# One transformer layer: causal self-attention, cross-attention and a quantised feed-forward projection

A Trainium2 kernel in raw Bass, and a series of changes to it. Each change is traced through the code, then its result is given.

The kernel runs two phases, each a block with one instruction stream per engine, eight fixed PSUM banks and hand-placed counting semaphores. `self_attention` sends 32 units, eight head pairs times four batches, through a software pipeline: TensorE makes projections, row maxima scores, shifted scores, sums and weighted values, ScalarE evacuates and exponentiates, VectorE reduces maxima and normalises, and GpSimd zeroes future keys and adds up partial sums. Each row's negated maximum is transposed into bank 7 (`su`), copied to `shift` and added to the scores by a matmul with `ones_r`; the same bank later takes the softmax sums. `rest_of_layer` loops twice over two batches for the output projection, cross-attention, quantised feed-forward and three layer norms. Within a block, engines hand over through waits on counts that completing instructions post.

## The inputs

The reference program's inputs, by name, type and shape:

~~~text
x: float32 [4, 512, 128]
ctx_1024: float32 [4, 77, 128]
L0_attn_Wq: float32 [16, 128, 64]
L0_attn_Wk: float32 [16, 128, 64]
L0_attn_Wv: float32 [16, 128, 64]
L0_attn_bq: float32 [16, 64]
L0_attn_bk: float32 [16, 64]
L0_attn_bv: float32 [16, 64]
L0_attn_Wo: float32 [1024, 128]
L0_attn_bo: float32 [128]
L0_xattn_Wq: float32 [128, 128]
L0_xattn_Wk: float32 [128, 128]
L0_xattn_Wv: float32 [128, 128]
L0_xattn_Wo: float32 [128, 128]
L0_ffn_kernel: bfloat16 [128, 128]
L0_ffn_input_scale: float32 [1]
L0_ffn_kernel_scale: float32 [1]
L0_ffn_bias: bfloat16 [128]
~~~

## The kernel

This version passes the check below.

~~~python
import numpy as np
import concourse.bass as bass
from concourse import mybir
from contextlib import ExitStack
B, S, E = 4, 512, 128
H, D = 16, 64
T = 128
NT = S // T
PAIRS = H // 2
UNITS = PAIRS * B
HALF = [slice(0, D), slice(D, 2 * D)]
def self_attention(nc, banks, attn_t, xT, w_qkv, b_qk, causal, ident_f, later, later_in):
    f32, f32r, bf16 = mybir.dt.float32, mybir.dt.float32r, mybir.dt.bfloat16
    ALU, ACT, AX = mybir.AluOpType, mybir.ActivationFunctionType, mybir.AxisListType
    ctx = ExitStack()
    with ctx:
        sb = lambda name, shape, dt=f32: ctx.enter_context(nc.sbuf_tensor(name, shape, dt))
        sem = lambda name: ctx.enter_context(nc.semaphore(name))
        x_t = sb("x_t", [128, B * S])
        x_hi = sb("x_hi", [128, B * S], f32r)
        x_lo = sb("x_lo", [128, B * S], f32r)
        w_all = sb("w_all", [128, PAIRS, 3, 2 * D])
        w_hi = sb("w_hi", [128, PAIRS, 2, 2 * D], f32r)
        w_lo = sb("w_lo", [128, PAIRS, 2, 2 * D], f32r)
        bias_qk = sb("bias_qk", [128, 2, PAIRS])
        neg_mask = sb("neg_mask", [128, S])
        unused = sb("unused", [128, 2, NT, S], bf16)
        ident_r = sb("ident_r", [128, 128])
        ones64 = sb("ones64", [128, D])
        ones_r = sb("ones_r", [128, 128], f32r)
        q_hi, q_lo, k_hi, k_lo = (sb(n, [128, 2, S], f32r) for n in ("q_hi", "q_lo", "k_hi", "k_lo"))
        v_nat = sb("v_nat", [128, 4, NT, 2 * D])
        neg_max = sb("neg_max", [128, 2, NT, 128])
        shift = sb("shift", [128, 2, S], f32r)
        probs = sb("probs", [128, 2, 2560])
        p_sum = sb("p_sum", [128, 2, 2, S - T])
        ln_sum = sb("ln_sum", [128, S])
        r_near = sb("r_near", [128, S])
        r_neg = sb("r_neg", [128, S])
        st = banks[:, 0:2, :]
        mx = banks[:, 2:4, :]
        aux = [banks[:, 4, :], banks[:, 5, :]]
        o_ps = banks[:, 6, :]
        su = banks[:, 7, :]
        x_in = [sem(f"x_in{b}") for b in range(B)]
        w_in, w_rest_in, const_in = sem("w_in"), sem("w_rest_in"), sem("const_in")
        x_hi_out, x_lo_out, w_hi_out, w_lo_out, filled = (
            sem("x_hi_out"), sem("x_lo_out"), sem("w_hi_out"), sem("w_lo_out"), sem("filled"))
        q_done, k_done, v_done, rows_done = sem("q_done"), sem("k_done"), sem("v_done"), sem("rows_done")
        max_done, st_done, o_done, sum_done = sem("max_done"), sem("st_done"), sem("o_done"), sem("sum_done")
        qh_out, kh_out, v_out, rows_out, exp_out = (
            sem("qh_out"), sem("kh_out"), sem("v_out"), sem("rows_out"), sem("exp_out"))
        ln_out, near_out = sem("ln_out"), sem("near_out")
        ql_out, kl_out, max_out, err_out, neg_out, o_out = (
            sem("ql_out"), sem("kl_out"), sem("max_out"), sem("err_out"), sem("neg_out"), sem("o_out"))
        masked, added, summed = sem("masked"), sem("added"), sem("summed")
        CONSTS = 16 * 3
        AT, STEP = (0, 1024, 1792, 1792 + 256), (512, 384, 384, 384)
        GROUPS = (((0, 0),), ((1, 0),), ((2, 0), (3, 256)))
        FILLS = (((3, 0),), ((2, 0),), ((1, 0), (0, 256)))
        def has(v):
            return 0 <= v < UNITS
        def place(v):
            return v // PAIRS, v % PAIRS
        def p_of(v, j, h, lo, hi):
            at = AT[j] + h * STEP[j]
            return probs[:, v % 2, at + lo:at + hi]
        block = ctx.enter_context(nc.Block())
        @block.tensor
        def _(pe):
            mm = nc.tensor.matmul
            def maxima(v, k):
                if k == 0:
                    pe.wait_ge(qh_out, v + 1)
                    pe.wait_ge(kh_out, v + 1)
                if v or k:
                    pe.wait_ge(max_out, 3 * v + k)
                for i, at in FILLS[k]:
                    n = (i + 1) * T
                    for h in (0, 1):
                        last = mm(mx[:, h, at:at + n], q_hi[HALF[h], v % 2, i * T:(i + 1) * T], k_hi[HALF[h], v % 2, 0:n],
                                  start=True, stop=True)
                last.then_inc(max_done, 1)
            def scores(v, g):
                par = v % 2
                if g == 0:
                    pe.wait_ge(ql_out, v + 1)
                    pe.wait_ge(kl_out, v + 1)
                if v or g:
                    pe.wait_ge(exp_out, 3 * v + g)
                for j, at in GROUPS[g]:
                    ks, n = slice(j * T, (j + 1) * T), S - j * T
                    for c, (k, q) in enumerate(((k_hi, q_hi), (k_hi, q_lo), (k_lo, q_hi))):
                        for h in (0, 1):
                            mm(st[:, h, at:at + n], k[HALF[h], par, ks], q[HALF[h], par, j * T:S],
                               start=(c == 0), stop=False)
                    if g == 0:
                        pe.wait_ge(rows_out, v + 1)
                    for h in (0, 1):
                        last = mm(st[:, h, at:at + n], ones_r[HALF[h], :], shift[HALF[h], par, j * T:S],
                                  start=False, stop=True)
                last.then_inc(st_done, 1)
            def rows(v):
                pe.wait_ge(max_out, 3 * v + 3)
                if v >= 2:
                    pe.wait_ge(neg_out, v - 1)
                for i in range(NT):
                    last = nc.tensor.transpose(su[:, i * T:(i + 1) * T], neg_max[:, v % 2, i, :], ident_r[:, :])
                last.then_inc(rows_done, 1)
            def sums(v):
                pe.wait_ge(summed, v + 1)
                if v + 1 >= UNITS:
                    pe.wait_ge(neg_out, v)
                for h in (0, 1):
                    mm(su[HALF[h], 0:T], ones64[:, :], p_of(v, 0, h, 0, T), start=True, stop=True)
                for h in (0, 1):
                    last = mm(su[HALF[h], T:S], ones64[:, :], p_sum[:, v % 2, h, :], start=True, stop=True)
                last.then_inc(sum_done, 1)
            def weigh(v, blocks):
                if blocks[0] == 0:
                    pe.wait_ge(masked, 3 * v + 3)
                    pe.wait_ge(v_out, v + 1)
                    if v:
                        pe.wait_ge(o_out, v)
                for j in blocks:
                    for h in (0, 1):
                        last = mm(o_ps[HALF[h], j * T:S], v_nat[:, v % 4, j, HALF[h]], p_of(v, j, h, 0, S - j * T),
                                  start=(j == 0), stop=(j == NT - 1))
                if blocks[-1] == NT - 1:
                    last.then_inc(o_done, 1)
            def values(v):
                b, p = place(v)
                if v:
                    pe.wait_ge(kl_out, v)
                elif v == 0:
                    pe.wait_ge(x_in[0], 16)
                if p == 0 and b:
                    pe.wait_ge(x_in[b], 16)
                for i in range(NT):
                    last = mm(aux[1][:, i * T:(i + 1) * T], x_t[:, b * S + i * T:b * S + (i + 1) * T],
                              w_all[:, p, 2, :], start=True, stop=True)
                last.then_inc(v_done, 1)
            def project(v):
                b, p = place(v)
                xs = slice(b * S, (b + 1) * S)
                if b == 0:
                    pe.wait_ge(w_lo_out, p + 1)
                if p == 0:
                    pe.wait_ge(x_lo_out, b + 1)
                if v:
                    pe.wait_ge(ql_out, v)
                for w, done in ((0, q_done), (1, k_done)):
                    if w == 1:
                        pe.wait_ge(v_out, v + 1)
                    mm(aux[w], w_hi[:, p, w, :], x_hi[:, xs], start=True, stop=False)
                    mm(aux[w], w_hi[:, p, w, :], x_lo[:, xs], start=False, stop=False)
                    mm(aux[w], w_lo[:, p, w, :], x_hi[:, xs], start=False, stop=True).then_inc(done, 1)
            def slot(u):
                if has(u):
                    scores(u, 0)
                if has(u + 1):
                    maxima(u + 1, 0)
                if has(u - 1):
                    sums(u - 1)
                if has(u):
                    scores(u, 1)
                if has(u - 1):
                    weigh(u - 1, (0,))
                if has(u + 1):
                    maxima(u + 1, 1)
                if has(u):
                    scores(u, 2)
                if has(u - 1):
                    weigh(u - 1, (1,))
                if has(u + 2):
                    values(u + 2)
                if has(u + 1):
                    maxima(u + 1, 2)
                if has(u - 1):
                    weigh(u - 1, (2, 3))
                if has(u + 2):
                    project(u + 2)
                if has(u + 1):
                    rows(u + 1)
            pe.wait_ge(w_in, 16)
            pe.wait_ge(const_in, CONSTS)
            pe.wait_ge(filled, 1)
            for u in range(-2, UNITS + 1):
                if u == -1:
                    pe.wait_ge(w_rest_in, 16)
                slot(u)
        @block.scalar
        def _(act):
            act.preload_act_table_set("natural_log_exp_and_others")
            def split_x(b):
                act.wait_ge(x_in[b], 16)
                nc.scalar.copy(x_hi[:, b * S:(b + 1) * S], x_t[:, b * S:(b + 1) * S]).then_inc(x_hi_out, 1)
            def exponentials(v, g):
                act.wait_ge(st_done, 3 * v + g + 1)
                j, n = GROUPS[g][0][0], STEP[g]
                nc.scalar.activation(probs[:, v % 2, AT[j]:AT[j] + 2 * n].rearrange("p (h s) -> p h s", h=2),
                                     st[:, :, 0:n], ACT.Exp, scale=D ** -0.5).then_inc(exp_out, 1)
            def slot(u):
                if has(u):
                    act.wait_ge(rows_done, u + 1)
                    nc.scalar.copy(shift[:, u % 2, :], su).then_inc(rows_out, 1)
                    exponentials(u, 0)
                if has(u - 1):
                    act.wait_ge(sum_done, u)
                    nc.scalar.activation(ln_sum[:, :], su, ACT.Ln).then_inc(ln_out, 1)
                if has(u):
                    exponentials(u, 1)
                if has(u - 1):
                    act.wait_ge(ln_out, u)
                    if u >= 2:
                        act.wait_ge(neg_out, u - 1)
                    nc.scalar.activation(r_near[:, :], ln_sum[:, :], ACT.Exp, scale=-1.0).then_inc(near_out, 1)
                if has(u):
                    exponentials(u, 2)
                if has(u + 2):
                    v = u + 2
                    p = place(v)[1]
                    act.wait_ge(v_done, v + 1)
                    nc.scalar.copy(v_nat[:, v % 4, :, :].rearrange("p i d -> p (i d)"), aux[1]).then_inc(v_out, 1)
                    for w, (done, dst, out) in enumerate(((q_done, q_hi, qh_out), (k_done, k_hi, kh_out))):
                        act.wait_ge(done, v + 1)
                        nc.scalar.activation(dst[:, v % 2, :], aux[w], ACT.Identity,
                                             bias=bias_qk[:, w, p:p + 1]).then_inc(out, 1)
            split_x(0)
            act.wait_ge(const_in, CONSTS)
            for u in range(-2, UNITS + 1):
                slot(u)
                if u % PAIRS == 2 and u // PAIRS + 1 < B:
                    split_x(u // PAIRS + 1)
        @block.vector
        def _(dve):
            V = nc.vector
            def split_x(b):
                dve.wait_ge(x_hi_out, b + 1)
                xs = slice(b * S, (b + 1) * S)
                V.tensor_tensor(x_lo[:, xs], x_t[:, xs], x_hi[:, xs].bitcast(f32), ALU.subtract).then_inc(x_lo_out, 1)
            def maxima(v, k):
                if k == 0 and v >= 2:
                    dve.wait_ge(rows_done, v - 1)
                dve.wait_ge(max_done, 3 * v + k + 1)
                for i, at in FILLS[k]:
                    n = (i + 1) * T
                    for h in (0, 1):
                        last = V.tensor_tensor_reduce(
                            out=unused[:, h, i, 0:n], in0=mx[:, h, at:at + n], in1=neg_mask[:, S - n:S], scale=-1.0,
                            scalar=3.0e38, op0=ALU.add, op1=ALU.min, accum_out=neg_max[:, v % 2, i, h * D:h * D + 1])
                last.then_inc(max_out, 1)
            def low_halves(v):
                p = place(v)[1]
                for w, ready, hi, lo, out in ((0, qh_out, q_hi, q_lo, ql_out), (1, kh_out, k_hi, k_lo, kl_out)):
                    dve.wait_ge(ready, v + 1)
                    V.scalar_tensor_tensor(
                        out=lo[:, v % 2, :], in0=aux[w], scalar=bias_qk[:, w, p:p + 1],
                        in1=hi[:, v % 2, :].bitcast(f32), op0=ALU.add, op1=ALU.subtract).then_inc(out, 1)
            def slot(u):
                if has(u + 1):
                    low_halves(u + 1)
                    maxima(u + 1, 0)
                    maxima(u + 1, 1)
                if has(u - 1):
                    dve.wait_ge(near_out, u)
                    V.tensor_tensor(su, su, r_near[:, :], ALU.mult).then_inc(err_out, 1)
                if has(u + 1):
                    maxima(u + 1, 2)
                if has(u - 1):
                    b, p = place(u - 1)
                    dve.wait_ge(err_out, u)
                    if u >= 2:
                        dve.wait_ge(o_out, u - 1)
                    V.scalar_tensor_tensor(out=r_neg[:, :], in0=su, scalar=2.0, in1=r_near[:, :],
                                           op0=ALU.subtract, op1=ALU.mult).then_inc(neg_out, 1)
                    dve.wait_ge(neg_out, u)
                    dve.wait_ge(o_done, u)
                    V.scalar_tensor_tensor(out=attn_t[:, p, b * S:(b + 1) * S], in0=o_ps, scalar=-1.0,
                                           in1=r_neg[:, :], op0=ALU.mult, op1=ALU.mult).then_inc(o_out, 1)
            split_x(0)
            dve.wait_ge(const_in, CONSTS)
            dve.wait_ge(filled, 1)
            for u in range(-1, UNITS + 1):
                slot(u)
                if u % PAIRS == 2 and u // PAIRS + 1 < B:
                    split_x(u // PAIRS + 1)
        @block.gpsimd
        def _(pool):
            def split_w(p):
                if p == 0:
                    pool.wait_ge(w_in, 16)
                elif p == 1:
                    pool.wait_ge(w_rest_in, 16)
                qk = w_all[:, p, 0:2, :]
                nc.gpsimd.tensor_copy(w_hi[:, p, :, :], qk).then_inc(w_hi_out, 1)
                pool.wait_ge(w_hi_out, p + 1)
                nc.gpsimd.tensor_tensor(w_lo[:, p, :, :], qk, w_hi[:, p, :, :].bitcast(f32),
                                        ALU.subtract).then_inc(w_lo_out, 1)
            def causal(blk, pattern):
                return nc.gpsimd.affine_select(out=blk, in_=blk, compare_op=ALU.is_ge, fill=0.0, base=0,
                                               pattern=pattern + [[1, T]], channel_multiplier=-1)
            def slot(u):
                if u + 3 < PAIRS:
                    split_w(u + 3)
                if not has(u):
                    return
                p, acc = probs[:, u % 2, :], p_sum[:, u % 2, :, :]
                heads = lambda j, lo, hi: p[:, AT[j]:AT[j] + 2 * STEP[j]].rearrange(
                    "p (h s) -> p h s", h=2)[:, :, lo:hi] if j < 3 else p[:, AT[2]:AT[2] + 2 * STEP[2]].rearrange(
                    "p (h s) -> p h s", h=2)[:, :, 256 + lo:256 + hi]
                for j in (0, 1):
                    pool.wait_ge(exp_out, 3 * u + j + 1)
                    causal(heads(j, 0, T), [[0, 2]]).then_inc(masked, 1)
                pool.wait_ge(masked, 3 * u + 2)
                if u >= 2:
                    pool.wait_ge(sum_done, u - 1)
                nc.gpsimd.tensor_tensor(acc[:, :, :], heads(0, T, S), heads(1, 0, S - T), ALU.add).then_inc(added, 1)
                pool.wait_ge(exp_out, 3 * u + 3)
                for j in (2, 3):
                    last = causal(heads(j, 0, T), [[0, 2]])
                last.then_inc(masked, 1)
                pool.wait_ge(masked, 3 * u + 3)
                pool.wait_ge(added, 2 * u + 1)
                nc.gpsimd.tensor_tensor(acc[:, :, T:], acc[:, :, T:], heads(2, 0, 2 * T), ALU.add).then_inc(added, 1)
                pool.wait_ge(added, 2 * u + 2)
                nc.gpsimd.tensor_tensor(acc[:, :, 2 * T:], acc[:, :, 2 * T:], heads(3, 0, T), ALU.add).then_inc(summed, 1)
            split_w(0)
            nc.gpsimd.memset(ones64[:, :], 1.0)
            nc.gpsimd.memset(ones_r[:, :].bitcast(f32), 1.0)
            nc.gpsimd.memset(neg_max[:, :, :, :], 0.0).then_inc(filled, 1)
            for u in range(-2, UNITS):
                slot(u)
        @block.sync
        def _(sp):
            sp.dma_start(w_all[:, 0, :, :], w_qkv[:, 0, :, :]).then_inc(w_in, 16)
            for b in range(B):
                sp.dma_start(x_t[:, b * S:(b + 1) * S], xT[:, b * S:(b + 1) * S]).then_inc(x_in[b], 16)
                if b == 0:
                    sp.dma_start(bias_qk[:, :, :], b_qk).then_inc(const_in, 16)
                    sp.dma_start(neg_mask[:, :], causal).then_inc(const_in, 16)
                    sp.dma_start(ident_r[:, :], ident_f).then_inc(const_in, 16)
                    sp.dma_start(w_all[:, 1:, :, :], w_qkv[:, 1:, :, :]).then_inc(w_rest_in, 16)
            for dst, src in later:
                sp.dma_start(dst, src).then_inc(later_in, 16)
HX, DK = 16, 8
C = 77
F = 128
EPS = 1e-5
def rest_of_layer(nc, banks, attn_t, consts, consts_in, x_nat, out):
    wo_s, bo_s, bv_s, ctx_s, wx_s, hmask, gmask, id_f, id_b, fk_s, sc_s, fb_s = consts
    f32, bf16, i32 = mybir.dt.float32, mybir.dt.bfloat16, mybir.dt.int32
    ALU, ACT, AX = mybir.AluOpType, mybir.ActivationFunctionType, mybir.AxisListType
    ctx = ExitStack()
    with ctx:
        sb = lambda name, shape, dt=f32: ctx.enter_context(nc.sbuf_tensor(name, shape, dt))
        sem = lambda name: ctx.enter_context(nc.semaphore(name))
        two = lambda name, shape, dt=f32: [sb(f"{name}{j}", shape, dt) for j in range(2)]
        bias_y = sb("bias_y", [128, 1])
        fkq = sb("fkq", [128, F], bf16)
        sc_r = sb("sc_r", [128, 2])
        sc_p = sb("sc_p", [128, 1])
        gm_c = sb("gm_c", [C, 4, 32])
        halves = sb("halves", [128, NT])
        k2_s = sb("k2_s", [128, B, C])
        v2_s = sb("v2_s", [C, B, E])
        k_heads = two("k_heads", [128, HX, C])
        v_heads = two("v_heads", [C, 4, 4, 32])
        x_s = sb("x_s", [128, B, NT, E])
        y_out = sb("y_out", [128, B, NT, E])
        y_t = two("y_t", [128, S])
        r_s = two("r_s", [128, NT, E])
        stats = two("stats", [128, NT, 6])
        mv = two("mv", [128, NT, 2])
        var_e = two("var_e", [128, NT])
        rstd = two("rstd", [128, NT])
        xn = two("xn", [128, NT, E])
        q2_t = two("q2_t", [128, S])
        mx = two("mx", [128, HX])
        ex = two("ex", [128, HX, C])
        p_t = sb("p_t", [C, 2, HX, T])
        rs2 = two("rs2", [128, S])
        x_b = two("x_b", [128, S], bf16)
        qv = two("qv", [128, S])
        qm = two("qm", [128, S])
        xq = two("xq", [128, S], bf16)
        xq_t = two("xq_t", [128, S], bf16)
        y_b = two("y_b", [128, S], bf16)
        scores = banks[:, 4:8, 0:4 * C].rearrange("p b (h k) -> p b h k", h=4)
        own = [banks[:, 2, :], banks[:, 3, :]]
        wo_ps = [banks[:, 4, :], banks[:, 5, :]]
        tp = [banks[:, 0, :], banks[:, 1, :]]
        tpb = [banks[:, j, 0:S // 2].bitcast(bf16) for j in range(2)]
        PER = 2 * (3 + 1 + 3 + 1 + 8 + 4)
        TWO_PER_TILE, ACT_PARTS = 2 * 2 * NT, 3 * 2 * NT
        (x_nat_in, kv_done, kv_out, heads_out, wo_done, wo_out, y_done, var_out, rstd_out, norm_out, xt_done,
         xt_out, q2_done, q2_out, sc_done, sc_out, max2_out, exp2_out, pt_done, pt_act_out, pt_dve_out, pv_done, o2_out,
         y2_done, quant_out, xqt_done, xqt_out, y3_done, y3_out, link_done, passed2, ffn_k_out, halves_out) = (
            sem(n + "_x") for n in ("""x_nat_in kv_done kv_out heads_out wo_done wo_out y_done var_out rstd_out
            norm_out xt_done xt_out q2_done q2_out sc_done sc_out max2_out exp2_out pt_done pt_act_out pt_dve_out pv_done
            o2_out y2_done quant_out xqt_done xqt_out y3_done y3_out link_done passed2 ffn_k_out halves_out""").split())
        stored = sem("stored")
        LOADS = 16 * len(consts)
        block = ctx.enter_context(nc.Block())
        @block.sync
        def _(sp):
            sp.dma_start(x_s[:, :, :, :], x_nat).then_inc(x_nat_in, 16)
            with sp.Fori(0, B // 2) as it:
                for j in (0, 1):
                    n = it * 2 + j
                    sp.wait_ge(norm_out, it * 6 + (4 + j + 1))
                    sp.dma_start(out[n, :, :, :], y_out[:, bass.ds(n, 1), :, :].rearrange("p o i e -> p (o i) e")
                                 ).then_inc(stored, 16)
            sp.wait_ge(stored, 16 * B)
        @block.tensor
        def _(pe):
            mm = nc.tensor.matmul
            pe.wait_ge(consts_in, LOADS)
            mm(own[0][:, 0:B * C], wx_s[:, 1, :], ctx_s[:, :, :].rearrange("p b k -> p (b k)"),
               start=True, stop=True).then_inc(kv_done, 1)
            for b in range(B):
                last = mm(own[1][0:C, b * E:(b + 1) * E], ctx_s[:, b, :], wx_s[:, 2, :], start=True, stop=True)
            last.then_inc(kv_done, 1)
            for p in range(PAIRS):
                last = mm(tp[0][:, 0:1], wo_s[:, p, :], bv_s[:, p:p + 1], start=(p == 0), stop=(p == PAIRS - 1))
            last.then_inc(kv_done, 1)
            pe.wait_ge(kv_out, 2)
            def four(dst, lhs, rhs, done, transpose=False):
                for i in range(NT):
                    sl = slice(i * T, (i + 1) * T)
                    if transpose:
                        last = nc.tensor.transpose(dst[:, sl], lhs(i), rhs)
                    else:
                        last = mm(dst[:, sl], lhs(i), rhs, start=True, stop=True)
                last.then_inc(done, 1)
            J = (0, 1)
            def project(it):
                for j in J:
                    for p in range(PAIRS):
                        last = mm(wo_ps[j], wo_s[:, p, :], attn_t[:, p, (it * 2 + j) * S:(it * 2 + j + 1) * S],
                                  start=(p == 0), stop=(p == PAIRS - 1))
                    last.then_inc(wo_done, 1)
            def round(it):
                n = lambda j: it * 2 + (j + 1)
                for j in J:
                    pe.wait_ge(wo_out, n(j))
                    four(own[j], lambda i: y_t[j][:, i * T:(i + 1) * T], id_f[:, :], y_done, True)
                for j in J:
                    pe.wait_ge(norm_out, it * 6 + (j + 1))
                    four(own[j], lambda i: xn[j][:, i, :], id_f[:, :], xt_done, True)
                for j in J:
                    pe.wait_ge(xt_out, n(j))
                    mm(own[j], wx_s[:, 0, :], r_s[j][:, :, :].rearrange("p i e -> p (i e)"),
                       start=True, stop=True).then_inc(q2_done, 1)
                pe.wait_ge(q2_out, n(1))
                pe.wait_ge(heads_out, n(1))
                def score(t):
                    j, i = divmod(t, NT)
                    for g in (0, 1):
                        if t > 0:
                            pe.wait_ge(sc_out, it * TWO_PER_TILE + (2 * t + g - 1))
                        for c in (2 * g, 2 * g + 1):
                            last = mm(banks[:, 4 + c, 0:4 * C], q2_t[j][:, i * T:(i + 1) * T],
                                      k_heads[j][:, 4 * c:4 * c + 4, :].rearrange("p h k -> p (h k)"),
                                      start=True, stop=True)
                        last.then_inc(sc_done, 1)
                def transposes(t, f):
                    for h in range(4):
                        last = nc.tensor.transpose(tp[f % 2][0:C, h * T:(h + 1) * T], ex[t % 2][:, 4 * f + h, :],
                                                   id_f[:, :])
                    last.then_inc(pt_done, 1)
                def weigh(t, part):
                    j, i = divmod(t, NT)
                    for a in range(4):
                        for g in range(4):
                            last = mm(own[part][32 * g:32 * g + 32, i * T:(i + 1) * T],
                                      (gm_c[:, a, :], v_heads[j][:, g, a, :])[part], p_t[:, t % 2, 4 * g + a, :],
                                      start=(a == 0), stop=(a == 3))
                    return last
                score(0)
                for t in range(2 * NT + 1):
                    if t + 1 < 2 * NT:
                        score(t + 1)
                    for part in (0, 1):
                        if t < 2 * NT:
                            if part == 0:
                                pe.wait_ge(exp2_out, it * (2 * NT) + (t + 1))
                            if part == 1 or t > 0:
                                pe.wait_ge(pt_act_out, it * ACT_PARTS + (3 * t - 1 + 2 * part))
                            transposes(t, 2 * part)
                            if part == 1:
                                pe.wait_ge(pt_dve_out, it * (2 * NT) + (t + 1))
                            elif t > 0:
                                pe.wait_ge(pt_act_out, it * ACT_PARTS + 3 * t)
                            transposes(t, 2 * part + 1)
                        if t > 0:
                            if part == 0:
                                pe.wait_ge(pt_act_out, it * ACT_PARTS + 3 * t)
                                pe.wait_ge(pt_dve_out, it * (2 * NT) + t)
                                if t == NT + 1:
                                    pe.wait_ge(o2_out, n(0))
                            last = weigh(t - 1, part)
                            if part == 1:
                                last.then_inc(pv_done, 1)
                for j in J:
                    pe.wait_ge(o2_out, n(1))
                    four(own[j], lambda i: y_t[j][:, i * T:(i + 1) * T], wx_s[:, 3, :], y2_done)
                if it + 1 < B // 2:
                    pe.wait_ge(sc_out, (it + 1) * TWO_PER_TILE)
                    project(it + 1)
                for j in J:
                    pe.wait_ge(quant_out, n(j))
                    four(tpb[j], lambda i: xq[j][:, i * T:(i + 1) * T], id_b[:, :], xqt_done, True)
                for j in J:
                    pe.wait_ge(xqt_out, n(j))
                    pe.wait_ge(ffn_k_out, 1)
                    four(own[j], lambda i: xq_t[j][:, i * T:(i + 1) * T], fkq[:, :], y3_done)
                pe.wait_ge(y3_out, n(1))
            project(0)
            for it in range(B // 2):
                round(it)
        @block.scalar
        def _(act):
            copy = nc.scalar.copy
            act.wait_ge(kv_done, 1)
            copy(k2_s[:, :, :].rearrange("p b k -> p (b k)"), own[0][:, 0:B * C]).then_inc(kv_out, 1)
            act.wait_ge(kv_done, 2)
            copy(v2_s[:, :, :].rearrange("p b e -> p (b e)"), own[1][0:C, :]).then_inc(kv_out, 1)
            act.wait_ge(consts_in, LOADS)
            act.wait_ge(kv_done, 3)
            nc.scalar.activation(bias_y[:, :], tp[0][:, 0:1], ACT.Identity, bias=bo_s[:, 0:1]).then_inc(kv_out, 1)
            act.wait_ge(kv_out, 3)
            with act.Fori(0, B // 2) as it:
                J = (0, 1)
                n = lambda j: it * 2 + (j + 1)
                for j in J:
                    act.wait_ge(wo_done, n(j))
                    nc.scalar.activation(y_t[j][:, :], wo_ps[j], ACT.Identity, bias=bias_y[:, 0:1]).then_inc(wo_out, 1)
                for j in J:
                    act.wait_ge(xt_done, n(j))
                    copy(r_s[j][:, :, :].rearrange("p i e -> p (i e)"), own[j]).then_inc(xt_out, 1)
                for j in J:
                    act.wait_ge(q2_done, n(j))
                    copy(q2_t[j][:, :], own[j]).then_inc(q2_out, 1)
                for t in range(2 * NT):
                    act.wait_ge(sc_out, it * TWO_PER_TILE + (2 * t + 2))
                    nc.scalar.activation(ex[t % 2][:, :, :], ex[t % 2][:, :, :], ACT.Exp,
                                         scale=DK ** -0.5).then_inc(exp2_out, 1)
                    for f in (0, 2, 3):
                        act.wait_ge(pt_done, it * (8 * NT) + (4 * t + f + 1))
                        copy(p_t[:, t % 2, 4 * f:4 * f + 4, :],
                             tp[f % 2][0:C, :].rearrange("p (h s) -> p h s", h=4)).then_inc(pt_act_out, 1)
                for j in J:
                    act.wait_ge(xqt_done, n(j))
                    copy(xq_t[j][:, :], tpb[j]).then_inc(xqt_out, 1)
                for j in J:
                    act.wait_ge(y3_done, n(j))
                    act.wait_ge(ffn_k_out, 1)
                    nc.scalar.activation(y_b[j][:, :], own[j], ACT.Copy, scale=sc_p[:, 0:1]).then_inc(y3_out, 1)
        @block.gpsimd
        def _(pool):
            nc.gpsimd.memset(halves[:, :], -0.5).then_inc(halves_out, 1)
            pool.wait_ge(halves_out, 1)
            with pool.Fori(0, B // 2) as it:
                for l in range(3):
                    for j in (0, 1):
                        c = it * 6 + (2 * l + j + 1)
                        pool.wait_ge(var_out, c)
                        nc.gpsimd.tensor_tensor(rstd[j][:, :], var_e[j][:, :], halves[:, :], ALU.pow).then_inc(rstd_out, 1)
        @block.vector
        def _(dve):
            V = nc.vector
            made = [0, None]
            def link(ins):
                made[0] += 1
                ins.then_inc(link_done, 1)
                dve.wait_ge(link_done, made[0] if made[1] is None else made[1] + made[0])
                dve.sem_inc(passed2, 1)
            def chain(steps, batches=(0, 1)):
                before = [None] * 2
                for step in steps:
                    for j in batches:
                        if before[j] is not None:
                            dve.wait_ge(link_done, before[j] if made[1] is None else made[1] + before[j])
                            dve.sem_inc(passed2, 1)
                        step(j).then_inc(link_done, 1)
                        made[0] += 1
                        before[j] = made[0]
            def rounding(src, scale_r, v, m):
                return (
                    lambda j: V.tensor_scalar(v(j), src(j), scale_r, None, ALU.mult),
                    lambda j: V.tensor_single_scalar(m(j).bitcast(i32), v(j).bitcast(i32), 0x7F800000, ALU.bitwise_and),
                    lambda j: V.tensor_scalar(m(j), m(j), 2.0 ** -6, 1.5 * 2 ** 20, ALU.max, ALU.mult),
                    lambda j: V.tensor_tensor(v(j), v(j), m(j), ALU.add),
                    lambda j: V.tensor_tensor(v(j), v(j), m(j), ALU.subtract),
                    lambda j: V.tensor_tensor(m(j), v(j), v(j), ALU.mult),
                    lambda j: V.tensor_scalar(m(j), m(j), 448.0 ** 2, 3.0e38, ALU.is_gt, ALU.mult),
                    lambda j: V.tensor_scalar(m(j), m(j), 3.0e38, 0.0, ALU.mult, ALU.mult))
            def bn(j):
                for i in range(NT):
                    last = V.bn_stats(out=stats[j][:, i, :], in_=r_s[j][:, i, :])
                return last
            def aggregate(j):
                for i in range(NT):
                    last = V.bn_aggr(out=mv[j][:, i, :], in_=stats[j][:, i, :])
                return last
            def layernorm(*residual):
                chain(residual + (bn, aggregate))
                for j in (0, 1):
                    dve.wait_ge(link_done, made[1] + made[0] - 1 + j)
                    dve.sem_inc(passed2, 1)
                    V.tensor_scalar(var_e[j][:, :], mv[j][:, :, 1], EPS, None, ALU.add).then_inc(var_out, 1)
            dve.wait_ge(consts_in, LOADS)
            V.tensor_copy(gm_c[:, :, :], gmask[0:C, :, :])
            link(V.reciprocal(sc_r[:, :], sc_s[:, :]))
            link(V.tensor_tensor(sc_p[:, :], sc_s[:, 0:1], sc_s[:, 1:2], ALU.mult))
            chain(rounding(lambda j: fk_s[:, :], sc_r[:, 1:2], lambda j: qv[0][:, 0:F], lambda j: qm[0][:, 0:F]), (0,))
            dve.wait_ge(link_done, made[0])
            V.tensor_tensor(fkq[:, :], qv[0][:, 0:F], qm[0][:, 0:F], ALU.add).then_inc(ffn_k_out, 1)
            dve.wait_ge(kv_out, 2)
            dve.wait_ge(x_nat_in, 16)
            base = made[0]
            with dve.Fori(0, B // 2) as it:
                made[0] = base
                made[1] = it * PER
                J = (0, 1)
                n = lambda j: it * 2 + (j + 1)
                flat = lambda t: t[:, :, :].rearrange("p i e -> p (i e)")
                for j in J:
                    b = it * 2 + j
                    V.tensor_tensor(k_heads[j][:, :, :], k2_s[:, bass.ds(b, 1), :].broadcast_to([128, HX, C]),
                                    hmask[:, :].unsqueeze(2).broadcast_to([128, HX, C]), ALU.mult)
                    for g in range(4):
                        last = V.tensor_tensor(
                            v_heads[j][:, g, :, :],
                            v2_s[:, bass.ds(b, 1), 32 * g:32 * g + 32].broadcast_to([C, 4, 32]),
                            gmask[0:C, :, :], ALU.mult)
                    last.then_inc(heads_out, 1)
                def add_heads(j):
                    dve.wait_ge(y_done, n(j))
                    return V.tensor_tensor(flat(r_s[j]), own[j],
                                           x_s[:, bass.ds(it * 2 + j, 1), :, :].rearrange("p o i e -> p (o i e)"), ALU.add)
                layernorm(add_heads)
                for j in J:
                    dve.wait_ge(rstd_out, it * 6 + (j + 1))
                    for i in range(NT):
                        last = V.tensor_scalar(xn[j][:, i, :], r_s[j][:, i, :], mv[j][:, i, 0:1], rstd[j][:, i:i + 1],
                                               ALU.subtract, ALU.mult)
                    last.then_inc(norm_out, 1)
                half = lambda m, g: m[:, 8 * g:8 * g + 8].rearrange("p (b h) -> p b h", b=2)
                def evacuate(t):
                    dve.wait_ge(pt_done, it * (8 * NT) + (4 * t + 2))
                    V.tensor_copy(p_t[:, t % 2, 4:8, :],
                                  tp[1][0:C, :].rearrange("p (h s) -> p h s", h=4)).then_inc(pt_dve_out, 1)
                def normalise(j):
                    dve.wait_ge(pv_done, it * (2 * NT) + NT * (j + 1))
                    link(V.reciprocal(rs2[j][:, :], own[0]))
                    V.tensor_tensor(y_t[j][:, :], own[1], rs2[j][:, :], ALU.mult).then_inc(o2_out, 1)
                for t in range(2 * NT):
                    for g in (0, 1):
                        dve.wait_ge(sc_done, it * TWO_PER_TILE + (2 * t + g + 1))
                        V.tensor_reduce(half(mx[t % 2], g), scores[:, 2 * g:2 * g + 2, :, :],
                                        axis=AX.X, op=ALU.max).then_inc(max2_out, 1)
                    if t > 0:
                        evacuate(t - 1)
                    for g in (0, 1):
                        dve.wait_ge(max2_out, it * TWO_PER_TILE + (2 * t + g + 1))
                        dve.sem_inc(passed2, 1)
                        if t > 1:
                            dve.wait_ge(pt_done, it * (8 * NT) + (4 * t - 4))
                        V.tensor_tensor(ex[t % 2][:, 8 * g:8 * g + 8, :].rearrange("p (b h) k -> p b h k", b=2),
                                        scores[:, 2 * g:2 * g + 2, :, :],
                                        half(mx[t % 2], g).unsqueeze(3).broadcast_to([128, 2, 4, C]),
                                        ALU.subtract).then_inc(sc_out, 1)
                    if t == NT + 1:
                        normalise(0)
                evacuate(2 * NT - 1)
                normalise(1)
                def add_context(j):
                    dve.wait_ge(y2_done, n(j))
                    return V.tensor_tensor(flat(r_s[j]), own[j], flat(xn[j]), ALU.add)
                def add_bias(j):
                    dve.wait_ge(y3_out, n(j))
                    return V.tensor_tensor(xq[j][:, :].rearrange("p (i e) -> p i e", i=NT),
                                           y_b[j][:, :].rearrange("p (i e) -> p i e", i=NT),
                                           fb_s[:, :].unsqueeze(1).broadcast_to([128, NT, F]), ALU.add)
                def add_ffn(j):
                    return V.tensor_tensor(flat(r_s[j]), xq[j][:, :], flat(xn[j]), ALU.add)
                for l in (1, 2):
                    if l == 2:
                        chain((lambda j: V.tensor_copy(x_b[j][:, :], flat(xn[j])),)
                              + rounding(lambda j: x_b[j][:, :], sc_r[:, 0:1], lambda j: qv[j][:, :], lambda j: qm[j][:, :]))
                        for j in J:
                            dve.wait_ge(link_done, made[1] + made[0] - 1 + j)
                            dve.sem_inc(passed2, 1)
                            V.tensor_tensor(xq[j][:, :], qv[j][:, :], qm[j][:, :], ALU.add).then_inc(quant_out, 1)
                        layernorm(add_bias, add_ffn)
                    else:
                        layernorm(add_context)
                    for j in J:
                        dve.wait_ge(rstd_out, it * 6 + (2 * l + j + 1))
                        for i in range(NT):
                            dst = xn[j][:, i, :] if l == 1 else y_out[:, bass.ds(it * 2 + j, 1), i, :].rearrange("p o e -> p (o e)")
                            last = V.tensor_scalar(dst, r_s[j][:, i, :], mv[j][:, i, 0:1],
                                                   rstd[j][:, i:i + 1], ALU.subtract, ALU.mult)
                        last.then_inc(norm_out, 1)
                        dve.wait_ge(norm_out, it * 6 + (2 * l + j + 1))
                assert made[0] - base == PER, made[0] - base
_INS = ["xT", "w_qkv", "b_qk", "b_v", "causal", "ident", "x_nat", "wo", "b_o", "ctx_t", "w_x", "head_mask",
        "group_mask", "ident_f", "ffn_k", "scales", "ffn_b"]
def program(nc, a, out):
    ctx = ExitStack()
    with ctx:
        banks = ctx.enter_context(nc.psum_tensor("banks", [128, 8, 512], mybir.dt.float32))
        attn_t = ctx.enter_context(nc.sbuf_tensor("attn_t", [128, PAIRS, B * S], mybir.dt.float32))
        f32, bf16 = mybir.dt.float32, mybir.dt.bfloat16
        consts, later = [], []
        for name, shape, dt in (("wo", [128, PAIRS, E], f32), ("b_o", [128, 1], f32), ("b_v", [128, PAIRS], f32),
                                ("ctx_t", [128, B, C], f32), ("w_x", [128, 4, E], f32), ("head_mask", [128, HX], f32),
                                ("group_mask", [128, 4, 32], f32), ("ident_f", [128, 128], f32),
                                ("ident", [128, 128], bf16), ("ffn_k", [128, F], bf16), ("scales", [128, 2], f32),
                                ("ffn_b", [128, F], bf16)):
            t = ctx.enter_context(nc.sbuf_tensor(name + "_s", shape, dt))
            consts.append(t)
            later.append((t[tuple(slice(None) for _ in shape)], a[name]))
        consts_in = ctx.enter_context(nc.semaphore("consts_in"))
        self_attention(nc, banks, attn_t, a["xT"], a["w_qkv"], a["b_qk"], a["causal"], a["ident_f"], later, consts_in)
        rest_of_layer(nc, banks, attn_t, consts, consts_in, a["x_nat"], out)
def kernel(**inputs):
    import concourse.bacc as bacc
    from concourse.bass_utils import run_bass_kernel_spmd as run
    g = {k: np.asarray(v) for k, v in inputs.items()}
    pairs = lambda w: w.transpose(1, 0, 2).reshape(E, PAIRS, 2 * D).transpose(1, 0, 2)
    x = g["x"]
    bf = g["L0_ffn_kernel"].dtype
    mask = np.zeros((T, S), np.float32)
    mask[:, S - T:] = np.where(np.arange(T)[None] > np.arange(T)[:, None], -3.0e38, 0.0)
    lay = {
        "xT": x.reshape(B * S, E).T,
        "w_qkv": np.stack([pairs(g["L0_attn_W" + n]) for n in "qkv"], 2).transpose(1, 0, 2, 3),
        "b_qk": np.stack([g["L0_attn_b" + n].reshape(PAIRS, 2 * D).T for n in "qk"], 1),
        "b_v": g["L0_attn_bv"].reshape(PAIRS, 2 * D).T,
        "causal": mask,
        "ident": np.eye(128).astype(bf),
        "x_nat": x.reshape(B, NT, T, E).transpose(2, 0, 1, 3),
        "wo": g["L0_attn_Wo"].reshape(PAIRS, 2 * D, E).transpose(1, 0, 2),
        "b_o": g["L0_attn_bo"].reshape(E, 1),
        "ctx_t": g["ctx_1024"].transpose(2, 0, 1),
        "w_x": np.stack([g["L0_xattn_W" + n].T for n in "qkvo"], 1),
        "head_mask": np.repeat(np.eye(HX, dtype=np.float32), DK, 0),
        "group_mask": np.broadcast_to(np.repeat(np.eye(4, dtype=np.float32), DK, 1), (128, 4, 32)),
        "ident_f": np.eye(128, dtype=np.float32),
        "ffn_k": g["L0_ffn_kernel"],
        "scales": np.broadcast_to(np.stack([g["L0_ffn_input_scale"], g["L0_ffn_kernel_scale"]], 1), (128, 2)),
        "ffn_b": np.broadcast_to(g["L0_ffn_bias"], (128, F)),
    }
    lay = {k: np.ascontiguousarray(v) for k, v in lay.items()}
    nc = bacc.Bacc("TRN2", target_bir_lowering=False, num_devices=1)
    a = {k: nc.dram_tensor(k, lay[k].shape, mybir.dt.from_np(lay[k].dtype), kind="ExternalInput").ap() for k in _INS}
    out = nc.dram_tensor("out", (B, T, NT, E), mybir.dt.float32, kind="ExternalOutput").ap()
    program(nc, a, out)
    r = run(nc, [lay], core_ids=[0])
    return r.results[0]["out"].transpose(0, 2, 1, 3).reshape(B, S, E)
~~~

## The check

Each version is built for the chip and then run in the instruction-level simulator with its race detector on. The run must end, and the outputs must be finite and agree with the reference within bounds. A version can fail by a data race (a PSUM bank conflict among them), a semaphore race, a deadlock, NaN or inf, wrong values, a read of memory that it has not written, or a refusal by the build. The simulator fills memory that was never written with NaN and refuses most reads of bytes that still belong to an earlier tile.

## Change 1, to the kernel above

~~~diff
--- before.py
+++ after.py
@@ -244,11 +244,8 @@
                     dve.wait_ge(rows_done, v - 1)
                 dve.wait_ge(max_done, 3 * v + k + 1)
                 for i, at in FILLS[k]:
-                    n = (i + 1) * T
-                    for h in (0, 1):
-                        last = V.tensor_tensor_reduce(
-                            out=unused[:, h, i, 0:n], in0=mx[:, h, at:at + n], in1=neg_mask[:, S - n:S], scale=-1.0,
-                            scalar=3.0e38, op0=ALU.add, op1=ALU.min, accum_out=neg_max[:, v % 2, i, h * D:h * D + 1])
+                    last = V.tensor_reduce(neg_max[:, v % 2, i, 0:128:D], mx[:, :, at:at + (i + 1) * T],
+                                           axis=AX.X, op=ALU.max, negate=True)
                 last.then_inc(max_out, 1)
             def low_halves(v):
                 p = place(v)[1]
~~~

Vector's `maxima` replaces the masked `tensor_tensor_reduce` calls by one negated `tensor_reduce` per query block over both heads, without `neg_mask`. Two things are to be checked: whether a shift taken over the diagonal block's future keys too keeps the exponentials and sums in `su` in range, and whether `neg_max[:, v % 2, i, 0:128:D]` receives each head's maximum in the column that `rows` and `shift` expect.

For query block `i` the reduction covers columns `at:at + (i + 1) * T`, so a row's shift is the maximum over its allowed keys and up to 127 later keys of the diagonal block. It is at least the allowed maximum, so no exponential exceeds 1 beyond the rounding of the high halves. GpSimd's `causal` still writes 0.0 over later keys before `sums`, and the shift is one factor common to `o_ps` and `su`, so it cancels. A sum vanishes only when a later raw score beats every allowed one by about 87 / `D ** -0.5`, near 700, far above the 64-term dot products that this scale is made for.

`mx[:, :, at:at + (i + 1) * T]` keeps the head in its middle dimension, and `AX.X` leaves two values per partition. `0:128:D` names columns 0 and 64, which `h * D:h * D + 1` named before; `negate=True` gives the same sign. The other 126 columns keep the zeros ordered by `filled`, so each `ones_r[HALF[h], :]` matmul adds one head's value. `max_out` still counts three per unit.

Verdict: it passes the check.

Result: the version passed the check.

## Change 2, on top of change 1

~~~diff
--- before.py
+++ after.py
@@ -9,7 +9,7 @@
 PAIRS = H // 2
 UNITS = PAIRS * B
 HALF = [slice(0, D), slice(D, 2 * D)]
-def self_attention(nc, banks, attn_t, xT, w_qkv, b_qk, causal, ident_f, later, later_in):
+def self_attention(nc, banks, attn_t, xT, w_qkv, b_qk, causal, ident, ident_f, later, later_in):
     f32, f32r, bf16 = mybir.dt.float32, mybir.dt.float32r, mybir.dt.bfloat16
     ALU, ACT, AX = mybir.AluOpType, mybir.ActivationFunctionType, mybir.AxisListType
     ctx = ExitStack()
@@ -23,8 +23,8 @@
         w_hi = sb("w_hi", [128, PAIRS, 2, 2 * D], f32r)
         w_lo = sb("w_lo", [128, PAIRS, 2, 2 * D], f32r)
         bias_qk = sb("bias_qk", [128, 2, PAIRS])
-        neg_mask = sb("neg_mask", [128, S])
-        unused = sb("unused", [128, 2, NT, S], bf16)
+        mask_b = sb("mask_b", [128, 2 * T], bf16)
+        ident_b = sb("ident_b", [128, 128], bf16)
         ident_r = sb("ident_r", [128, 128])
         ones64 = sb("ones64", [128, D])
         ones_r = sb("ones_r", [128, 128], f32r)
@@ -54,10 +54,11 @@
         ql_out, kl_out, max_out, err_out, neg_out, o_out = (
             sem("ql_out"), sem("kl_out"), sem("max_out"), sem("err_out"), sem("neg_out"), sem("o_out"))
         masked, added, summed = sem("masked"), sem("added"), sem("summed")
-        CONSTS = 16 * 3
+        CONSTS = 16 * 4
         AT, STEP = (0, 1024, 1792, 1792 + 256), (512, 384, 384, 384)
         GROUPS = (((0, 0),), ((1, 0),), ((2, 0), (3, 256)))
         FILLS = (((3, 0),), ((2, 0),), ((1, 0), (0, 256)))
+        DIAGONAL = (slice(384, 512), slice(256, 384), slice(128, 384))
         def has(v):
             return 0 <= v < UNITS
         def place(v):
@@ -78,8 +79,12 @@
                 for i, at in FILLS[k]:
                     n = (i + 1) * T
                     for h in (0, 1):
-                        last = mm(mx[:, h, at:at + n], q_hi[HALF[h], v % 2, i * T:(i + 1) * T], k_hi[HALF[h], v % 2, 0:n],
-                                  start=True, stop=True)
+                        mm(mx[:, h, at:at + n], q_hi[HALF[h], v % 2, i * T:(i + 1) * T], k_hi[HALF[h], v % 2, 0:n],
+                           start=(at == 0), stop=False, skip_group_check=True)
+                for h in (0, 1):
+                    cols = DIAGONAL[k]
+                    last = mm(mx[:, h, cols], ident_b[:, :], mask_b[:, 0:cols.stop - cols.start],
+                              start=False, stop=True, skip_group_check=True)
                 last.then_inc(max_done, 1)
             def scores(v, g):
                 par = v % 2
@@ -110,7 +115,7 @@
             def sums(v):
                 pe.wait_ge(summed, v + 1)
                 if v + 1 >= UNITS:
-                    pe.wait_ge(neg_out, v)
+                    pe.wait_ge(rows_out, UNITS)
                 for h in (0, 1):
                     mm(su[HALF[h], 0:T], ones64[:, :], p_of(v, 0, h, 0, T), start=True, stop=True)
                 for h in (0, 1):
@@ -335,7 +340,8 @@
                 sp.dma_start(x_t[:, b * S:(b + 1) * S], xT[:, b * S:(b + 1) * S]).then_inc(x_in[b], 16)
                 if b == 0:
                     sp.dma_start(bias_qk[:, :, :], b_qk).then_inc(const_in, 16)
-                    sp.dma_start(neg_mask[:, :], causal).then_inc(const_in, 16)
+                    sp.dma_start(mask_b[:, :], causal).then_inc(const_in, 16)
+                    sp.dma_start(ident_b[:, :], ident).then_inc(const_in, 16)
                     sp.dma_start(ident_r[:, :], ident_f).then_inc(const_in, 16)
                     sp.dma_start(w_all[:, 1:, :, :], w_qkv[:, 1:, :, :]).then_inc(w_rest_in, 16)
             for dst, src in later:
@@ -721,7 +727,7 @@
             consts.append(t)
             later.append((t[tuple(slice(None) for _ in shape)], a[name]))
         consts_in = ctx.enter_context(nc.semaphore("consts_in"))
-        self_attention(nc, banks, attn_t, a["xT"], a["w_qkv"], a["b_qk"], a["causal"], a["ident_f"], later, consts_in)
+        self_attention(nc, banks, attn_t, a["xT"], a["w_qkv"], a["b_qk"], a["causal"], a["ident"], a["ident_f"], later, consts_in)
         rest_of_layer(nc, banks, attn_t, consts, consts_in, a["x_nat"], out)
 def kernel(**inputs):
     import concourse.bacc as bacc
@@ -730,14 +736,13 @@
     pairs = lambda w: w.transpose(1, 0, 2).reshape(E, PAIRS, 2 * D).transpose(1, 0, 2)
     x = g["x"]
     bf = g["L0_ffn_kernel"].dtype
-    mask = np.zeros((T, S), np.float32)
-    mask[:, S - T:] = np.where(np.arange(T)[None] > np.arange(T)[:, None], -3.0e38, 0.0)
+    mask = np.where(np.arange(T)[None] > np.arange(T)[:, None], -3.0e38, 0.0).astype(np.float32)
     lay = {
         "xT": x.reshape(B * S, E).T,
         "w_qkv": np.stack([pairs(g["L0_attn_W" + n]) for n in "qkv"], 2).transpose(1, 0, 2, 3),
         "b_qk": np.stack([g["L0_attn_b" + n].reshape(PAIRS, 2 * D).T for n in "qk"], 1),
         "b_v": g["L0_attn_bv"].reshape(PAIRS, 2 * D).T,
-        "causal": mask,
+        "causal": np.concatenate([mask, mask], 1).astype(bf),
         "ident": np.eye(128).astype(bf),
         "x_nat": x.reshape(B, NT, T, E).transpose(2, 0, 1, 3),
         "wo": g["L0_attn_Wo"].reshape(PAIRS, 2 * D, E).transpose(1, 0, 2),
~~~

The causal mask enters `mx` through a bf16 identity matmul in `maxima`, and the last unit's `sums` waits on `rows_out` instead of `neg_out`. Two things are to be checked: whether each mask matmul adds to finished scores in exactly the `DIAGONAL` columns, and whether Vector's reads of `su` for the preceding unit are finished before the last `sums` writes `su`.

For k = 0 and 1 each bank of `mx` has one fill, at `at == 0`. For k = 2, block 1 starts the bank on columns 0:256, and block 0 lands on 256:384 with `start=False` over cleared bits, so it overwrites. The mask matmuls then add to written columns 384:512, 256:384 and 128:384, the diagonals of blocks 3, 2 and 1 with 0. The first place holds.

`su` is bank 7. For earlier units `rows(v + 1)`, issued before `sums(v)`, waits for `neg_out` to reach `v`, which covers Vector's reads of `su` for unit `v - 1`. Unit 31 has no `rows(32)`. Its new wait, `rows_out` at 32, was already passed in `scores(31, 0)`, before `sums(30)` wrote `su`. `summed` at 32 leads back through GpSimd to ScalarE's exponentials, and TensorE's newest wait on Vector is `o_out` at 30, unit 29.

So Vector's in-place multiply and its `r_neg` read of `su` for unit 30 are unordered against `sums(31)` writing partitions 0 to 63 of bank 7. The Trainium skill, "PSUM — Partial Sum Buffer", makes such an overlap a collision.

Verdict: it fails with a data race.

Result: the version failed with a data race.

~~~text
PsumBankConflict: PSUM bank conflict (core 0): PE WRITE(banks) and the earlier DVE READ(banks) both use PSUM bank 7, partitions 0-31, and nothing orders them: the earlier instruction is DVE instruction #288 and engine PE is only synchronized with DVE instructions through #286. Two engines may not access one 2048-byte PSUM bank within the same 32-partition quadrant at the same time, reads included and whether or not their bytes overlap (here partitions 0-127 on DVE and 0-63 on PE): the bank is one single-ported RAM per partition and the hardware does not arbitrate. On trn2 the NEFF runs to completion and NRT reports TRAINIUM_NC_ERROR_TYPE_PSUM_COLLISION (NRT_EXEC_COMPLETED_WITH_ERR, code 1004), a colliding read can return corrupted data and a colliding Activation or DVE write is mostly dropped; measured for every pairing of a PE write, an Activation read or write and a DVE read or write in one block, clean across quadrants and across banks. Order the two with a semaphore wait, or put them on different banks. (neuron-cc's scheduler fences such pairs, in a pass concourse does not run; Tile serializes the accesses to each PSUM bank.)
[cut]
~~~

## Change 3, on top of change 1

~~~diff
--- before.py
+++ after.py
@@ -9,7 +9,7 @@
 PAIRS = H // 2
 UNITS = PAIRS * B
 HALF = [slice(0, D), slice(D, 2 * D)]
-def self_attention(nc, banks, attn_t, xT, w_qkv, b_qk, causal, ident_f, later, later_in):
+def self_attention(nc, banks, attn_t, xT, w_qkv, b_qk, causal, ident, ident_f, later, later_in):
     f32, f32r, bf16 = mybir.dt.float32, mybir.dt.float32r, mybir.dt.bfloat16
     ALU, ACT, AX = mybir.AluOpType, mybir.ActivationFunctionType, mybir.AxisListType
     ctx = ExitStack()
@@ -23,8 +23,8 @@
         w_hi = sb("w_hi", [128, PAIRS, 2, 2 * D], f32r)
         w_lo = sb("w_lo", [128, PAIRS, 2, 2 * D], f32r)
         bias_qk = sb("bias_qk", [128, 2, PAIRS])
-        neg_mask = sb("neg_mask", [128, S])
-        unused = sb("unused", [128, 2, NT, S], bf16)
+        mask_b = sb("mask_b", [128, 2 * T], bf16)
+        ident_b = sb("ident_b", [128, 128], bf16)
         ident_r = sb("ident_r", [128, 128])
         ones64 = sb("ones64", [128, D])
         ones_r = sb("ones_r", [128, 128], f32r)
@@ -54,10 +54,11 @@
         ql_out, kl_out, max_out, err_out, neg_out, o_out = (
             sem("ql_out"), sem("kl_out"), sem("max_out"), sem("err_out"), sem("neg_out"), sem("o_out"))
         masked, added, summed = sem("masked"), sem("added"), sem("summed")
-        CONSTS = 16 * 3
+        CONSTS = 16 * 4
         AT, STEP = (0, 1024, 1792, 1792 + 256), (512, 384, 384, 384)
         GROUPS = (((0, 0),), ((1, 0),), ((2, 0), (3, 256)))
         FILLS = (((3, 0),), ((2, 0),), ((1, 0), (0, 256)))
+        DIAGONAL = (slice(384, 512), slice(256, 384), slice(128, 384))
         def has(v):
             return 0 <= v < UNITS
         def place(v):
@@ -78,8 +79,12 @@
                 for i, at in FILLS[k]:
                     n = (i + 1) * T
                     for h in (0, 1):
-                        last = mm(mx[:, h, at:at + n], q_hi[HALF[h], v % 2, i * T:(i + 1) * T], k_hi[HALF[h], v % 2, 0:n],
-                                  start=True, stop=True)
+                        mm(mx[:, h, at:at + n], q_hi[HALF[h], v % 2, i * T:(i + 1) * T], k_hi[HALF[h], v % 2, 0:n],
+                           start=(at == 0), stop=False, skip_group_check=True)
+                for h in (0, 1):
+                    cols = DIAGONAL[k]
+                    last = mm(mx[:, h, cols], ident_b[:, :], mask_b[:, 0:cols.stop - cols.start],
+                              start=False, stop=True, skip_group_check=True)
                 last.then_inc(max_done, 1)
             def scores(v, g):
                 par = v % 2
@@ -335,7 +340,8 @@
                 sp.dma_start(x_t[:, b * S:(b + 1) * S], xT[:, b * S:(b + 1) * S]).then_inc(x_in[b], 16)
                 if b == 0:
                     sp.dma_start(bias_qk[:, :, :], b_qk).then_inc(const_in, 16)
-                    sp.dma_start(neg_mask[:, :], causal).then_inc(const_in, 16)
+                    sp.dma_start(mask_b[:, :], causal).then_inc(const_in, 16)
+                    sp.dma_start(ident_b[:, :], ident).then_inc(const_in, 16)
                     sp.dma_start(ident_r[:, :], ident_f).then_inc(const_in, 16)
                     sp.dma_start(w_all[:, 1:, :, :], w_qkv[:, 1:, :, :]).then_inc(w_rest_in, 16)
             for dst, src in later:
@@ -721,7 +727,7 @@
             consts.append(t)
             later.append((t[tuple(slice(None) for _ in shape)], a[name]))
         consts_in = ctx.enter_context(nc.semaphore("consts_in"))
-        self_attention(nc, banks, attn_t, a["xT"], a["w_qkv"], a["b_qk"], a["causal"], a["ident_f"], later, consts_in)
+        self_attention(nc, banks, attn_t, a["xT"], a["w_qkv"], a["b_qk"], a["causal"], a["ident"], a["ident_f"], later, consts_in)
         rest_of_layer(nc, banks, attn_t, consts, consts_in, a["x_nat"], out)
 def kernel(**inputs):
     import concourse.bacc as bacc
@@ -730,14 +736,13 @@
     pairs = lambda w: w.transpose(1, 0, 2).reshape(E, PAIRS, 2 * D).transpose(1, 0, 2)
     x = g["x"]
     bf = g["L0_ffn_kernel"].dtype
-    mask = np.zeros((T, S), np.float32)
-    mask[:, S - T:] = np.where(np.arange(T)[None] > np.arange(T)[:, None], -3.0e38, 0.0)
+    mask = np.where(np.arange(T)[None] > np.arange(T)[:, None], -3.0e38, 0.0).astype(np.float32)
     lay = {
         "xT": x.reshape(B * S, E).T,
         "w_qkv": np.stack([pairs(g["L0_attn_W" + n]) for n in "qkv"], 2).transpose(1, 0, 2, 3),
         "b_qk": np.stack([g["L0_attn_b" + n].reshape(PAIRS, 2 * D).T for n in "qk"], 1),
         "b_v": g["L0_attn_bv"].reshape(PAIRS, 2 * D).T,
-        "causal": mask,
+        "causal": np.concatenate([mask, mask], 1).astype(bf),
         "ident": np.eye(128).astype(bf),
         "x_nat": x.reshape(B, NT, T, E).transpose(2, 0, 1, 3),
         "wo": g["L0_attn_Wo"].reshape(PAIRS, 2 * D, E).transpose(1, 0, 2),
~~~

The causal mask, now bf16 in `mask_b`, is added to the scores in `mx` by identity matmuls in `maxima`, with `const_in` counting four loads. Two things are to be checked: whether `start=(at == 0)` makes the second fill of a bank overwrite and the mask matmul accumulate, and whether the `DIAGONAL` columns and `mask_b` slices match each query block's diagonal keys.

Head `h` fills its own bank of `mx`. For k = 0 and 1 the only fill has `at == 0`, so it starts the bank on all 128 partitions. For k = 2, block 1 starts it on columns 0:256 and block 0 follows on 256:384 with `start=False`. The Trainium skill, "PSUM — Partial Sum Buffer", states that a start clears the written bits of the whole bank and that a later matmul overwrites where the bit is clear and adds where it is set. Block 0 therefore overwrites, and the mask matmul, after both fills, accumulates.

Block `i`'s diagonal keys sit at column `at + i * T`: 384:512 for block 3, 256:384 for block 2, then 128:256 for block 1 and 256:384 for block 0. `DIAGONAL` names exactly these, the last two joined as 128:384. Its widths 128, 128 and 256 take `mask_b` slices of one, one and two copies, matching `np.concatenate([mask, mask], 1)`. With `ident_b` stationary, row q receives -3.0e38, finite in bf16, only where k > q. Four loads of 16 make 64, equal to `CONSTS`, before TensorE starts.

Verdict: it passes the check.

Result: the version passed the check.

## Change 4, on top of change 3

~~~diff
--- before.py
+++ after.py
@@ -79,12 +79,8 @@
                 for i, at in FILLS[k]:
                     n = (i + 1) * T
                     for h in (0, 1):
-                        mm(mx[:, h, at:at + n], q_hi[HALF[h], v % 2, i * T:(i + 1) * T], k_hi[HALF[h], v % 2, 0:n],
-                           start=(at == 0), stop=False, skip_group_check=True)
-                for h in (0, 1):
-                    cols = DIAGONAL[k]
-                    last = mm(mx[:, h, cols], ident_b[:, :], mask_b[:, 0:cols.stop - cols.start],
-                              start=False, stop=True, skip_group_check=True)
+                        last = mm(mx[:, h, at:at + n], q_hi[HALF[h], v % 2, i * T:(i + 1) * T], k_hi[HALF[h], v % 2, 0:n],
+                                  start=True, stop=True)
                 last.then_inc(max_done, 1)
             def scores(v, g):
                 par = v % 2
~~~

TensorE's `maxima` drops the identity matmuls that add `mask_b` and issues each score matmul as its own group with `start=True, stop=True`. Two things are to be checked: whether the second `start=True` fill in a bank of `mx` leaves the first fill's scores intact for the reduction, and whether maxima that include the diagonal block's future keys keep the sums in `su` in range.

Only k = 2 puts two fills into one bank: block 1 on columns 0:256, then block 0 on 256:384, now with its own `start=True`. The Trainium skill, "PSUM — Partial Sum Buffer", states that a start clears the bank's written bits and leaves the data. The columns are disjoint, each score comes from a single matmul, and nothing accumulates into `mx` afterwards, so cleared bits on 0:256 change no value. `max_done` is on the last fill, and Vector's two `tensor_reduce` calls read 0:256 and 256:384 after it; the next fill waits for `max_out`.

Without the mask, a row's shift is the maximum over its block's diagonal keys and all earlier ones. This is never below the allowed maximum, so no exponential exceeds 1 beyond rounding, and a sum over at most 512 keys cannot overflow. GpSimd's `causal` zeroes future keys before `summed` lets `sums` run. The surplus shift divides `o_ps` and `su` alike; only a raw gap near 87 * 8, about 700, would empty a sum, far beyond 64-term scores. `const_in` still receives 64.

Verdict: it passes the check.

Result: the version passed the check.
